# Pool-side drain step ahead of the indirect row gathers in the GRU, GCN and soft-attention phases

A Trainium2 kernel in raw Bass, reviewed for correctness before it was run.

## The reference

~~~python
import numpy as np
import jax
import jax.numpy as jnp
def _softmax(x, axis=-1):
    return jax.nn.softmax(x, axis=axis)
def _gelu(x):
    return jax.nn.gelu(x, approximate=True)
def _silu(x):
    return jax.nn.silu(x)
def _sigmoid(x):
    return jax.nn.sigmoid(x)
def _layernorm(x, axis=-1, eps=1e-05):
    m = jnp.mean(x, axis=axis, keepdims=True)
    v = jnp.var(x, axis=axis, keepdims=True)
    return (x - m) / jnp.sqrt(v + eps)
def _scatter_add(tgt, idx, src, axis=0):
    return tgt.at[idx].add(src)
def _segment_sum(src, seg, n):
    return jax.ops.segment_sum(src, seg, n)
kernel_name = 'mk_gnn_preln_d4_gnn_r8_dc490e'
def setup_inputs(seed: int=0):
    np.random.seed(seed)
    _w = jnp.asarray
    def _rec_inputs():
        import jax
        import jax.numpy as jnp
        _gk = jax.random.key(seed)
        x = -0.000202 + 1 * jax.random.normal(jax.random.fold_in(_gk, 1), (12500, 128), jnp.float32)
        src = jax.random.randint(jax.random.fold_in(_gk, 2), (200000,), 0, 12500, jnp.int32)
        dst = jax.random.randint(jax.random.fold_in(_gk, 3), (200000,), 0, 12500, jnp.int32)
        _o = jnp.argsort(dst, stable=True)
        src = src[_o]
        dst = dst[_o]
        edge_attr_64 = -8.16379e-05 + 0.999858 * jax.random.normal(jax.random.fold_in(_gk, 12), (200000, 64), jnp.float32)
        edge_type_50 = jax.random.randint(jax.random.fold_in(_gk, 14), (200000,), 0, 50, jnp.int32)
        edge_type_9 = jax.random.randint(jax.random.fold_in(_gk, 15), (200000,), 0, 9, jnp.int32)
        return (x, src, dst, edge_attr_64, edge_type_50, edge_type_9)
    x, src, dst, edge_attr_64, edge_type_50, edge_type_9 = _rec_inputs()
    def _L0_gnn_setup():
        import jax, jax.numpy as jnp
        import numpy as np
        NUM_EDGE_TYPES = 8
        HIDDEN = 128
        N_NODES = 6250
        N_EDGES = 75000
        def _gru_cell(x, h, W_ih, W_hh, b_ih, b_hh):
            H = h.shape[-1]
            gi = x @ W_ih.T + b_ih
            gh = h @ W_hh.T + b_hh
            i_r, i_z, i_n = (gi[:, :H], gi[:, H:2 * H], gi[:, 2 * H:])
            h_r, h_z, h_n = (gh[:, :H], gh[:, H:2 * H], gh[:, 2 * H:])
            r = jax.nn.sigmoid(i_r + h_r)
            z = jax.nn.sigmoid(i_z + h_z)
            n = jnp.tanh(i_n + r * h_n)
            return (1.0 - z) * n + z * h
        key = jax.random.key(seed)
        ks = jax.random.split(key, 10)
        H = HIDDEN
        h = jax.random.normal(ks[0], (N_NODES, H), dtype=jnp.float32)
        edge_index = jax.random.randint(ks[1], (2, N_EDGES), 0, N_NODES, dtype=jnp.int32)
        edge_type = jax.random.randint(ks[2], (N_EDGES,), 0, NUM_EDGE_TYPES + 1, dtype=jnp.int32)
        s = 1.0 / np.sqrt(H)
        W_msg = jax.random.uniform(ks[3], (H, H), jnp.float32, -s, s)
        b_msg = jax.random.uniform(ks[4], (H,), jnp.float32, -s, s)
        edge_embed = jax.random.normal(ks[5], (NUM_EDGE_TYPES + 1, H), dtype=jnp.float32)
        W_ih = jax.random.uniform(ks[6], (3 * H, H), jnp.float32, -s, s)
        W_hh = jax.random.uniform(ks[7], (3 * H, H), jnp.float32, -s, s)
        b_ih = jax.random.uniform(ks[8], (3 * H,), jnp.float32, -s, s)
        b_hh = jax.random.uniform(ks[9], (3 * H,), jnp.float32, -s, s)
        return {'h': h, 'edge_index': edge_index, 'edge_type': edge_type, 'num_nodes': N_NODES, 'W_msg': W_msg, 'b_msg': b_msg, 'edge_embed': edge_embed, 'W_ih': W_ih, 'W_hh': W_hh, 'b_ih': b_ih, 'b_hh': b_hh}
    _L0_gnn_all = _L0_gnn_setup()
    _L0_gnn_in = {k: v for k, v in _L0_gnn_all.items() if k in ('W_msg', 'b_msg', 'edge_embed', 'W_ih', 'W_hh', 'b_ih', 'b_hh')}
    del _L0_gnn_all
    def _L1_gnn_setup():
        import jax, jax.numpy as jnp
        import numpy as np
        N_NODES = 12500
        N_EDGES = 400000
        DIM = 128
        LN_EPS = 1e-05
        key = jax.random.key(seed)
        k1, k2, k3, k4 = jax.random.split(key, 4)
        x = jax.random.normal(k1, (N_NODES, DIM), dtype=jnp.float32)
        edge_index = jax.random.randint(k2, (2, N_EDGES), 0, N_NODES, dtype=jnp.int64)
        scale = 1.0 / np.sqrt(DIM)
        W = jax.random.uniform(k3, (DIM, DIM), minval=-scale, maxval=scale, dtype=jnp.float32)
        b = jax.random.uniform(k4, (DIM,), minval=-scale, maxval=scale, dtype=jnp.float32)
        gamma = jnp.ones((DIM,), dtype=jnp.float32)
        beta = jnp.zeros((DIM,), dtype=jnp.float32)
        return {'x': x, 'edge_index': edge_index, 'W': W, 'b': b, 'gamma': gamma, 'beta': beta}
    _L1_gnn_all = _L1_gnn_setup()
    _L1_gnn_in = {k: v for k, v in _L1_gnn_all.items() if k in ('W', 'b', 'gamma', 'beta')}
    del _L1_gnn_all
    def _L2_gnn_setup():
        import jax, jax.numpy as jnp
        import numpy as np
        N_ENT = 2048
        N_REL = 50
        D = 128
        B = 4
        E = 32768
        key = jax.random.key(seed)
        k1, k2, k3, k4, k5, k6 = jax.random.split(key, 6)
        x = jax.random.normal(k1, (N_ENT, D), dtype=jnp.float32)
        bases = jax.random.normal(k2, (B, D, D), dtype=jnp.float32) * 0.05
        comps = jax.random.normal(k3, (N_REL, B), dtype=jnp.float32)
        alpha = jax.random.normal(k4, (N_REL, 1), dtype=jnp.float32)
        edge_index = jax.random.randint(k5, (2, E), 0, N_ENT, dtype=jnp.int64)
        edge_type = jax.random.randint(k6, (E,), 0, N_REL, dtype=jnp.int64)
        return {'x': x, 'bases': bases, 'comps': comps, 'alpha': alpha, 'edge_index': edge_index, 'edge_type': edge_type}
    _L2_gnn_all = _L2_gnn_setup()
    _L2_gnn_in = {k: v for k, v in _L2_gnn_all.items() if k in ('bases', 'comps', 'alpha')}
    del _L2_gnn_all
    def _L3_gnn_setup():
        import jax, jax.numpy as jnp
        import numpy as np
        N_NODES = 12500
        N_EDGES = 200000
        NDIM_IN = 128
        EDIMS = 64
        NDIM_OUT = 128
        NUM_HEADS = 4
        HEAD_DIM = NDIM_OUT // NUM_HEADS
        key = jax.random.key(seed)
        ks = jax.random.split(key, 10)
        in_dim = NDIM_IN + EDIMS
        b1 = float(np.sqrt(6.0 / (in_dim + NDIM_OUT)))
        b2 = float(np.sqrt(6.0 / (NDIM_OUT + NDIM_OUT)))
        bav = float(np.sqrt(6.0 / (NUM_HEADS + HEAD_DIM)))
        return {'nfeats': jax.random.normal(ks[0], (N_NODES, NDIM_IN), dtype=jnp.float32), 'efeats': jax.random.normal(ks[1], (N_EDGES, EDIMS), dtype=jnp.float32), 'src': jax.random.randint(ks[2], (N_EDGES,), 0, N_NODES, dtype=jnp.int32), 'dst': jax.random.randint(ks[3], (N_EDGES,), 0, N_NODES, dtype=jnp.int32), 'W_proj_w': jax.random.uniform(ks[4], (NDIM_OUT, in_dim), jnp.float32, -b1, b1), 'W_proj_b': jnp.zeros((NDIM_OUT,), jnp.float32), 'attn_vec': jax.random.uniform(ks[5], (NUM_HEADS, HEAD_DIM), jnp.float32, -bav, bav), 'W_out_w': jax.random.uniform(ks[6], (NDIM_OUT, NDIM_OUT), jnp.float32, -b2, b2), 'W_out_b': jnp.zeros((NDIM_OUT,), jnp.float32), 'ln_gamma': jnp.ones((NDIM_OUT,), jnp.float32), 'ln_beta': jnp.zeros((NDIM_OUT,), jnp.float32)}
    _L3_gnn_all = _L3_gnn_setup()
    _L3_gnn_in = {k: v for k, v in _L3_gnn_all.items() if k in ('W_proj_w', 'W_proj_b', 'attn_vec', 'W_out_w', 'W_out_b', 'ln_gamma', 'ln_beta')}
    del _L3_gnn_all
    return {'x': x, 'src': src, 'dst': dst, 'edge_attr_64': edge_attr_64, 'edge_type_50': edge_type_50, 'edge_type_9': edge_type_9, 'L0_gnn_W_msg': _L0_gnn_in['W_msg'], 'L0_gnn_b_msg': _L0_gnn_in['b_msg'], 'L0_gnn_edge_embed': _L0_gnn_in['edge_embed'], 'L0_gnn_W_ih': _L0_gnn_in['W_ih'], 'L0_gnn_W_hh': _L0_gnn_in['W_hh'], 'L0_gnn_b_ih': _L0_gnn_in['b_ih'], 'L0_gnn_b_hh': _L0_gnn_in['b_hh'], 'L1_gnn_W': _L1_gnn_in['W'], 'L1_gnn_b': _L1_gnn_in['b'], 'L1_gnn_gamma': _L1_gnn_in['gamma'], 'L1_gnn_beta': _L1_gnn_in['beta'], 'L2_gnn_bases': _L2_gnn_in['bases'], 'L2_gnn_comps': _L2_gnn_in['comps'], 'L2_gnn_alpha': _L2_gnn_in['alpha'], 'L3_gnn_W_proj_w': _L3_gnn_in['W_proj_w'], 'L3_gnn_W_proj_b': _L3_gnn_in['W_proj_b'], 'L3_gnn_attn_vec': _L3_gnn_in['attn_vec'], 'L3_gnn_W_out_w': _L3_gnn_in['W_out_w'], 'L3_gnn_W_out_b': _L3_gnn_in['W_out_b'], 'L3_gnn_ln_gamma': _L3_gnn_in['ln_gamma'], 'L3_gnn_ln_beta': _L3_gnn_in['ln_beta']}
def reference(x, src, dst, edge_attr_64, edge_type_50, edge_type_9, L0_gnn_W_msg, L0_gnn_b_msg, L0_gnn_edge_embed, L0_gnn_W_ih, L0_gnn_W_hh, L0_gnn_b_ih, L0_gnn_b_hh, L1_gnn_W, L1_gnn_b, L1_gnn_gamma, L1_gnn_beta, L2_gnn_bases, L2_gnn_comps, L2_gnn_alpha, L3_gnn_W_proj_w, L3_gnn_W_proj_b, L3_gnn_attn_vec, L3_gnn_W_out_w, L3_gnn_W_out_b, L3_gnn_ln_gamma, L3_gnn_ln_beta):
    import jax
    import jax.numpy as jnp
    def _L0_gnn_ref(h, edge_index, edge_type, num_nodes, W_msg, b_msg, edge_embed, W_ih, W_hh, b_ih, b_hh):
        import jax, jax.numpy as jnp
        import numpy as np
        NUM_EDGE_TYPES = 8
        HIDDEN = 128
        N_NODES = 6250
        N_EDGES = 75000
        def _gru_cell(x, h, W_ih, W_hh, b_ih, b_hh):
            H = h.shape[-1]
            gi = x @ W_ih.T + b_ih
            gh = h @ W_hh.T + b_hh
            i_r, i_z, i_n = (gi[:, :H], gi[:, H:2 * H], gi[:, 2 * H:])
            h_r, h_z, h_n = (gh[:, :H], gh[:, H:2 * H], gh[:, 2 * H:])
            r = jax.nn.sigmoid(i_r + h_r)
            z = jax.nn.sigmoid(i_z + h_z)
            n = jnp.tanh(i_n + r * h_n)
            return (1.0 - z) * n + z * h
        src = edge_index[0]
        dst = edge_index[1]
        src_h = h[src] @ W_msg.T + b_msg
        emb = edge_embed[jnp.clip(edge_type, 0, NUM_EDGE_TYPES)]
        msg = src_h + emb
        messages = jax.ops.segment_sum(msg, dst, num_segments=num_nodes)
        h_new = _gru_cell(messages, h[:num_nodes], W_ih, W_hh, b_ih, b_hh)
        result = jnp.zeros_like(h).at[:num_nodes].set(h_new)
        return result
    def _L1_gnn_ref(x, edge_index, W, b, gamma, beta):
        import jax, jax.numpy as jnp
        import numpy as np
        N_NODES = 12500
        N_EDGES = 400000
        DIM = 128
        LN_EPS = 1e-05
        N = x.shape[0]
        loops = jnp.arange(N, dtype=edge_index.dtype)
        row = jnp.concatenate([edge_index[0], loops])
        col = jnp.concatenate([edge_index[1], loops])
        deg = jax.ops.segment_sum(jnp.ones_like(col, dtype=x.dtype), col, num_segments=N)
        deg_inv_sqrt = jnp.where(deg > 0, jax.lax.rsqrt(jnp.maximum(deg, 1.0)), 0.0)
        norm = deg_inv_sqrt[row] * deg_inv_sqrt[col]
        msg = norm[:, None] * x[row]
        agg = jax.ops.segment_sum(msg, col, num_segments=N)
        out = agg @ W.T + b
        mean = jnp.mean(out, axis=-1, keepdims=True)
        var = jnp.mean(jnp.square(out - mean), axis=-1, keepdims=True)
        out = (out - mean) * jax.lax.rsqrt(var + LN_EPS) * gamma + beta
        return out
    def _L2_gnn_ref(x, bases, comps, alpha, edge_index, edge_type):
        import jax, jax.numpy as jnp
        import numpy as np
        N_ENT = 2048
        N_REL = 50
        D = 128
        B = 4
        E = 32768
        n = x.shape[0]
        row, col = (edge_index[0], edge_index[1])
        ones = jnp.ones(row.shape, x.dtype)
        deg = jax.ops.segment_sum(ones, row, num_segments=n)
        deg_inv = jnp.where(deg > 0, jax.lax.rsqrt(jnp.maximum(deg, 1.0)), 0.0)
        norm = deg_inv[row] * deg_inv[col]
        h_j = x[col]
        c_e = comps[edge_type]
        hj_b = c_e[:, :, None] * h_j[:, None, :]
        msg = jnp.einsum('ebd,bdf->ef', hj_b, bases)
        msg = msg * alpha[edge_type] * norm[:, None]
        out = jax.ops.segment_sum(msg, row, num_segments=n)
        return out
    def _L3_gnn_ref(nfeats, efeats, src, dst, W_proj_w, W_proj_b, attn_vec, W_out_w, W_out_b, ln_gamma, ln_beta):
        import jax, jax.numpy as jnp
        import numpy as np
        N_NODES = 12500
        N_EDGES = 200000
        NDIM_IN = 128
        EDIMS = 64
        NDIM_OUT = 128
        NUM_HEADS = 4
        HEAD_DIM = NDIM_OUT // NUM_HEADS
        N = nfeats.shape[0]
        H, D = attn_vec.shape
        x = jnp.concatenate([nfeats[src], efeats], axis=1)
        x_proj = (x @ W_proj_w.T + W_proj_b).reshape(-1, H, D)
        e = jnp.sum(x_proj * attn_vec, axis=-1)
        emax = jax.ops.segment_max(e, dst, num_segments=N)
        ex = jnp.exp(e - emax[dst])
        denom = jax.ops.segment_sum(ex, dst, num_segments=N)
        alpha = ex / denom[dst]
        m = (x_proj * alpha[:, :, None]).reshape(-1, H * D)
        h_neigh = jax.ops.segment_sum(m, dst, num_segments=N)
        h = jax.nn.relu((h_neigh + nfeats) @ W_out_w.T + W_out_b)
        mu = jnp.mean(h, axis=-1, keepdims=True)
        var = jnp.mean((h - mu) ** 2, axis=-1, keepdims=True)
        return (h - mu) * jax.lax.rsqrt(var + 1e-05) * ln_gamma + ln_beta
    edge_index = jnp.stack([src, dst])
    h = jnp.maximum(_layernorm(x, axis=-1), 0.0)
    x = x + _L0_gnn_ref(h, edge_index, edge_type_9, 12500, L0_gnn_W_msg, L0_gnn_b_msg, L0_gnn_edge_embed, L0_gnn_W_ih, L0_gnn_W_hh, L0_gnn_b_ih, L0_gnn_b_hh)
    h = jnp.maximum(_layernorm(x, axis=-1), 0.0)
    x = x + _L1_gnn_ref(h, edge_index, L1_gnn_W, L1_gnn_b, L1_gnn_gamma, L1_gnn_beta)
    h = jnp.maximum(_layernorm(x, axis=-1), 0.0)
    x = x + _L2_gnn_ref(h, L2_gnn_bases, L2_gnn_comps, L2_gnn_alpha, edge_index, edge_type_50)
    h = jnp.maximum(_layernorm(x, axis=-1), 0.0)
    x = x + _L3_gnn_ref(h, edge_attr_64, src, dst, L3_gnn_W_proj_w, L3_gnn_W_proj_b, L3_gnn_attn_vec, L3_gnn_W_out_w, L3_gnn_W_out_b, L3_gnn_ln_gamma, L3_gnn_ln_beta)
    return x
_drawn_inputs = setup_inputs
def setup_inputs(seed=0):
    import zlib
    import numpy as np
    out = dict(_drawn_inputs(seed))
    spreads = {'L1_gnn_gamma': (1.0, 0.2),
     'L1_gnn_beta': (0.0, 0.1),
     'L3_gnn_W_proj_b': (0.0, 0.1),
     'L3_gnn_W_out_b': (0.0, 0.1),
     'L3_gnn_ln_gamma': (1.0, 0.2),
     'L3_gnn_ln_beta': (0.0, 0.1)}
    factors = {'L0_gnn_b_ih': 6.321, 'L0_gnn_b_hh': 7.879}
    for name, (base, spread) in spreads.items():
        noise = np.random.default_rng([zlib.crc32(name.encode()), seed]).standard_normal(out[name].shape)
        drawn = base * np.exp(spread * noise) if base else spread * noise
        out[name] = jnp.asarray(drawn.astype(out[name].dtype))
    for name, factor in factors.items():
        out[name] = (out[name] * factor).astype(out[name].dtype)
    return out
~~~

## The kernel before

This version passed the check below.

Parts that the change does not touch are left out, as marked.

~~~python
from contextlib import ExitStack
import concourse.bass as bass
from concourse import mybir
P = 128
F = 128
J = 4
GE = P * J
W = 64
U = 4
GB = 8
R = 8
LAG = 2
DEN = 32
IB = 4
SC = 8
AB = 2
B = 2 * SC
Q = 4
COPIES = 4
T9 = 9
T50 = 50
HEADS = 4
HD = F // HEADS
ED = 64
BASES = 4
IDS = 5
EPS = 1e-5
FAR = -1.0e6
BIG = 1.0e30
ALU = mybir.AluOpType
ACT = mybir.ActivationFunctionType
AX_X = mybir.AxisListType.X
# ... lines 33 to 56 left out
WEIGHTS = {
# ... lines 58 to 61 left out
EARLY = ("msg_wT", "ih_wT", "hh_wT", "gcn_wT", "bases", "gate_b", "gcn_b", "gcn_gamma", "gcn_beta", "embed_b", "ones", "node_wT", "proj_b")
# ... lines 63 to 75 left out
def setup_phase(nc, S, a, t):
    NB, NGP, NT, N, TR = S.NB, S.NGP, S.NT, S.N, S.NR // P
# ... lines 78 to 80 left out
    CHUNKS = 4
    cuts = [full_n * q // CHUNKS for q in range(CHUNKS + 1)]
    ends = cuts[:CHUNKS] + [TR]
    with ExitStack() as c:
        sb = lambda n, s, d=F32: c.enter_context(nc.sbuf_tensor(f"setup_{n}", s, d))
        sem = lambda n: c.enter_context(nc.semaphore(n))
# ... lines 87 to 106 left out
        ps_small = c.enter_context(nc.psum_tensor("ps_small", [P, 512], F32))
        ps_base = c.enter_context(nc.psum_tensor("ps_base", [P, 512], F32))
        ps_ones = c.enter_context(nc.psum_tensor("ps_ones", [P, 512], F32))
        ps_t = [c.enter_context(nc.psum_tensor(f"ps_t{k}", [P, J, P], F32)) for k in range(2)]
# ... lines 111 to 124 left out
        ps_w = [c.enter_context(nc.psum_tensor(f"w_ps{k}", [P, 512], F32)) for k in range(2)]
        ps_head = c.enter_context(nc.psum_tensor("w_ps_head", [P, 512], F32))
# ... lines 127 to 529 left out
def sum_gru_phase(nc, S, t):
    NGP, NR, PAIRS = S.NGP, S.NR, S.PAIRS
    both = t["big"]
    HI = S.NT
    with ExitStack() as c:
        sb = lambda n, s, d=F32: c.enter_context(nc.sbuf_tensor(f"L0_{n}", s, d))
        sem = lambda n: c.enter_context(nc.semaphore(f"L0_{n}"))
        ps = lambda n, s=[P, 512]: c.enter_context(nc.psum_tensor(f"L0_{n}", s, F32))
        slot = sb("slot", [P, R, J], I32)
        mark, drained = sb("mark", [1, 1]), sem("drained")
        rows = sb("rows", [P, R, J, F])
        onehot = sb("onehot", [P, U, J, W])
# ... lines 542 to 565 left out
        CA, C, PADS = 6, 21, NR // P - 2 * PAIRS
        block = c.enter_context(nc.Block())
        @block.sync
        def _(sp):
            sp.dma_start(type9[:, :], t["T9"]).then_inc(prep, 16)
            full_n = S.N // P * P
            flat = lambda a: a[0:full_n, :].rearrange("(p n) f -> p (n f)", p=P)
            sp.dma_start(flat(t["X0"]), flat(t["x"])).then_inc(x_copied, 16)
            if full_n < S.N:
                sp.dma_start(t["X0"][full_n:S.N, :], t["x"][full_n:S.N, :]).then_inc(x_copied, 16)
            sp.wait_ge(start, 3)
            if S.N < 2 * PAIRS * P:
                sp.dma_start(t["X0"][S.N:2 * PAIRS * P, :], zeros[0:2 * PAIRS * P - S.N, 0:F]).then_inc(x_copied, 16)
            n = 0
            for k in range(COPIES):
                flat = t["scat"][k].rearrange("(p n) f -> p (n f)", p=P)
                for q in range(16):
                    sp.dma_start(flat[:, q * (S.NR // 16):(q + 1) * (S.NR // 16)], zeros[:, 0:S.NR // 16]).then_inc(cleared, 16)
                    n += 16
            none = zeros[:, 0:F].rearrange("p (n f) -> p n f", f=F)
            for q in range(PADS):
                sp.dma_start(tiles_of(t["H1"], 2 * PAIRS + q, 1), none).then_inc(h_out, 16)
                sp.dma_start(tiles_of(t["X1"], 2 * PAIRS + q, 1), none).then_inc(x_out, 16)
            sp.wait_ge(x_copied, 16 * (1 + (full_n < S.N) + (S.N < 2 * PAIRS * P)))
            def load_turning(m, groups):
                sp.wait_ge(turned, m + 1)
                sp.dma_start(h_a[:, :, :], tiles_of(t["H0"], m * 2, 2)).then_inc(h_in, 16)
            def load_mixing(m, groups):
                sp.wait_ge(dv, m * C + C)
                sp.nop(nofuse=True)
                sp.dma_start(h_b[:, :, :], tiles_of(t["H0"], m * 2, 2)).then_inc(b_in, 16)
                sp.dma_start(x_b[:, :, :], tiles_of(t["X0"], m * 2, 2)).then_inc(b_in, 16)
            def store_x(m, groups):
                sp.wait_ge(dv, m * C + C + 10)
                sp.nop(nofuse=True)
                sp.dma_start(tiles_of(t["X1"], m * 2, 2), x1[:, :, :]).then_inc(x_out, 16)
            def store_h(m, groups):
                sp.wait_ge(acted, m * CA + CA)
                sp.nop(nofuse=True)
                sp.dma_start(tiles_of(t["H1"], m * 2, 2), h1[:, :, :]).then_inc(h_out, 16)
            with_nodes(sp, S, t, [], [(0, load_turning), (4, load_mixing), (12, store_x), (14, store_h)])
            sp.wait_ge(cleared, n)
            sp.wait_ge(x_out, (PAIRS + PADS) * 16)
            sp.wait_ge(h_out, (PAIRS + PADS) * 16)
        @block.gpsimd
        def _(pool):
            def gather(i, r, w, s):
                k = s % R
                if empty(i, w, s):
                    return
                pool.wait_ge(idx_ready, r * GB + s + 1)
                pool.nop(nofuse=True)
                pool.memset(mark[:, :], 0.0).then_inc(drained, 1)
                pool.wait_ge(drained, r * GB + s + 1)
                pool.nop(nofuse=True)
                for j in range(J):
                    pool.indirect_dma_start(rows[:, k, j, :], None, t["H0"],
                                            bass.IndirectOffsetOnAxis(ap=slot[:, k, j:j + 1], axis=0)
                                            ).then_inc(gathered[k], 16)
            with_nodes(pool, S, t, [(0, gather)], [])
        @block.scalar
        def _(act):
            act.sem_inc(copied, 2)
            def give_indices(i, r, w, s):
                act.wait_ge(multiplied, r * GB + s + 1)
                act.activation(slot[:, s % R, :], t["src_i"][:, ds((i * GB + s) * J, J)], ACT.Copy).then_inc(idx_ready, 1)
            def stage_sums(m, groups):
                act.wait_ge(added, groups + 2)
                act.wait_ge(gated, m + 1)
                act.activation(sums[:, :, :], both[:, :, ds(m * (2 * P), 2 * P)], ACT.Copy).then_inc(staged, 1)
            def copy_turned(m, groups):
                act.wait_ge(turned, m + 2)
                act.wait_ge(gated, m + 1)
                act.activation(hT[:, :], ps_h[:, 0:2 * P], ACT.Copy).then_inc(copied, 1)
            def copy_message(m, groups):
                act.wait_ge(messaged, m + 1)
                act.activation(msgT[:, :], ps_msg[:, 0:2 * P], ACT.Copy).then_inc(copied, 1)
            def sigmoids(m, groups):
                act.wait_ge(dv, m * C + C + 2)
                act.activation(rz[:, :, :], gates[:, :, 0:2 * F], ACT.Sigmoid).then_inc(acted, 1)
            def tanhs(m, groups):
                act.wait_ge(dv, m * C + C + 4)
                act.activation(n_out[:, :, :], cand[:, :, :], ACT.Tanh).then_inc(acted, 1)
            def roots(m, groups):
                act.wait_ge(dv, m * C + C + 17)
                act.activation(var[:, :], var[:, :], ACT.Sqrt).then_inc(acted, 1)
                act.activation(deg[:, :], deg[:, :], ACT.Sqrt).then_inc(acted, 1)
            def normed(m, groups):
                act.wait_ge(dv, m * C + 2 * C)
                act.wait_ge(h_out, (m + PADS) * 16)
                for k in range(2):
                    act.activation(h1[:, k, :], x1[:, k, :], ACT.Relu, bias=mean[:, k:k + 1], scale=var[:, k:k + 1]).then_inc(acted, 1)
            with_nodes(act, S, t, [(R, give_indices)],
                       [(0, stage_sums), (1, copy_turned), (2, copy_message), (6, sigmoids), (8, tanhs), (11, roots), (13, normed)])
        @block.vector
        def _(v):
            v.memset(both[:, :, :], 0.0).then_inc(added, 1)
            for k in range(2):
                v.memset(ps_sum[k][:, :], 0.0).then_inc(counts, 1)
            v.memset(none[:, :], 0.0).then_inc(counts, 1)
            v.tensor_copy(ps_columns[:, 0:P], t["iota"][:, :]).then_inc(start, 1)
            v.memset(t["dinv_in"][:, :], 0.0).then_inc(start, 1)
            v.memset(zeros[:, :], 0.0).then_inc(start, 1)
            v.sem_inc(added, 1)
            v.sem_inc(dv, C)
            v.wait_ge(prep, 16)
            v.wait_ge(start, 3)
            def make_hots(i, r, w, s):
# ... lines 674 to 786 left out
def sum_gcn_phase(nc, S, t):
    NGP, NT, NR, PAIRS = S.NGP, S.NT, S.NR, S.PAIRS
    acc = t["big"]
    with ExitStack() as c:
        sb = lambda n, s, d=F32: c.enter_context(nc.sbuf_tensor(f"L1_{n}", s, d))
        sem = lambda n: c.enter_context(nc.semaphore(f"L1_{n}"))
        ps = lambda n: c.enter_context(nc.psum_tensor(f"L1_{n}", [P, 512], F32))
        slot = sb("slot", [P, R, J], I32)
        mark, drained = sb("mark", [1, 1]), sem("drained")
        rows = sb("rows", [P, R, J, F])
        onehot = sb("onehot", [P, U, J, W])
        src_f = sb("src_f", [P, NGP * J])
        before = sb("before", [P, P])
        trash = sb("trash", [P, 1])
        dup, off, idx = sb("dup", [P, NGP * J]), sb("off", [P, NGP * J]), sb("idx", [P, NGP * J], I32)
        id_rows = sb("id_rows", [IDS, GB // IB, IB, GE], BF16)
        types = sb("types", [T50, GB // IB, IB, GE], BF16)
        type_hot, coef = sb("type_hot", [T50, 2, GE], BF16), sb("coef", [3 * BASES, GB // IB, IB, GE], BF16)
        same, same_b = sb("same", [P, J, P]), sb("same_b", [P, J, P])
        ps_sum = [ps(f"sum{k}") for k in range(2)]
        ps_src, ps_coef, ps_columns = ps("ps_src"), ps("ps_coef"), ps("ps_columns")
        PREP = 12
        idx_ready, multiplied, made, added = sem("idx_ready"), sem("multiplied"), sem("made"), sem("added")
        gathered = [sem(f"gathered{k}") for k in range(R)]
        idx_out = sem("idx_out")
        consts, prep, spread, hot, coeffed, copied, dv = (
            sem(n) for n in ("consts", "prep", "spread", "hot", "coeffed", "copied", "dv"))
        ids_in, coef_out = [sem(f"ids_in{k}") for k in range(2)], [sem(f"coef_out{k}") for k in range(2)]
        h_n, x_n, aggs, x2, h2 = sb("h_n", [P, 2, F]), sb("x_n", [P, 2, F]), sb("aggs", [P, 2 * P]), sb("x2", [P, 2, F]), sb("h2", [P, 2, F])
        hT, prod, zeros = sb("hT", [P, 2 * P]), sb("prod", [P, 2, BASES * F]), sb("zeros", [P, 1, BASES * F])
        stats, mean, var, tmp, deg = sb("stats", [P, 2, 6]), sb("mean", [P, 2]), sb("var", [P, 2]), sb("tmp", [P, 2]), sb("deg", [P, NT])
        ps_a, ps_h2, ps_b = ps("ps_a"), ps("ps_h2"), ps("ps_b")
        h_in, x_out, hb_out, degrees = sem("h_in"), sem("x_out"), sem("hb_out"), sem("degrees")
        mixed, based, rooted, finished, node_dv = (sem(n) for n in ("mixed", "based", "rooted", "finished", "node_dv"))
        C, CF, PADS = 30, 5, NR // P - 2 * PAIRS
        block = c.enter_context(nc.Block())
        @block.sync
        def _(sp):
            sp.wait_ge(degrees, 2)
            for q in range(PADS):
                sp.dma_start(tiles_of(t["HB"], 2 * PAIRS + q, 1), zeros[:, :, :]).then_inc(hb_out, 16)
                sp.dma_start(tiles_of(t["X2"], 2 * PAIRS + q, 1), zeros[:, :, 0:F]).then_inc(x_out, 16)
            def load_ids(i, r, w, s):
                if s % IB == 0:
                    k = s // IB
                    sp.wait_ge(spread, r * GB + s + 1)
                    sp.wait_ge(hot, r * GB + s + 1)
                    sp.nop(nofuse=True)
                    sp.dma_start(types[:, k, :, :], bcast(t["rows"][ds(i * GB + s, IB), IDS - 1, :], 0, T50)).then_inc(ids_in[k], 16)
                    sp.dma_start(id_rows[:, k, :, :], t["rows"][ds(i * GB + s, IB), 0:IDS, :].rearrange("a m e -> m a e")
                                 ).then_inc(ids_in[k], 16)
            with_nodes(sp, S, t, [(0, load_ids)], [])
            sp.wait_ge(prep, PREP)
            sp.dma_start(t["IDX"], idx[:, :]).then_inc(idx_out, 16)
            sp.wait_ge(idx_out, 16)
        @block.gpsimd
        def _(pool):
            pool.memset(before[:, :], 1.0).then_inc(consts, 1)
            pool.wait_ge(consts, 1)
            pool.affine_select(out=before[:, :], in_=before[:, :], compare_op=ALU.is_gt, fill=0.0, base=0,
                               pattern=[[-1, P]], channel_multiplier=1).then_inc(consts, 1)
            def gather(i, r, w, s):
                k = s % R
                pool.wait_ge(idx_ready, r * GB + s + 1)
                pool.nop(nofuse=True)
                pool.memset(mark[:, :], 0.0).then_inc(drained, 1)
                pool.wait_ge(drained, r * GB + s + 1)
                pool.nop(nofuse=True)
                for j in range(J):
                    pool.indirect_dma_start(rows[:, k, j, :], None, t["H1"],
                                            bass.IndirectOffsetOnAxis(ap=slot[:, k, j:j + 1], axis=0)
                                            ).then_inc(gathered[k], 16)
            with_nodes(pool, S, t, [(0, gather)], [])
        @block.scalar
        def _(act):
            for k in range(2):
                act.dma_start(coef[:, k, 0, :], t["rows"][0, 0:1, :].broadcast_to([3 * BASES, GE])).then_inc(coef_out[k], 16)
            act.wait_ge(degrees, 3)
            act.activation(deg[:, :], deg[:, :], ACT.Sqrt).then_inc(degrees, 1)
            act.sem_inc(finished, CF)
            def give_indices(i, r, w, s):
                act.wait_ge(multiplied, r * GB + s + 1)
                act.activation(slot[:, s % R, :], t["src_i"][:, ds((i * GB + s) * J, J)], ACT.Copy).then_inc(idx_ready, 1)
            def store_coefficients(i, r, w, s):
                n, k = r * GB + s, s // IB
                act.wait_ge(coeffed, n + 3)
                if s % IB == 0:
                    act.wait_ge(coef_out[k], r * 16 + 16)
                act.activation(coef[:, k, s % IB, :], ps_coef[0:3 * BASES, :], ACT.Copy).then_inc(copied, 1)
                if s % IB == IB - 1:
                    act.wait_ge(copied, n + 2)
                    act.dma_start(t["rows"][ds(i * GB + (s - IB + 1), IB), IDS:, :].rearrange("a m e -> m a e"), coef[:, k, :, :]
                                  ).then_inc(coef_out[k], 16)
            def root_first(m, groups):
                act.wait_ge(node_dv, m * C + C + 12)
                act.activation(var[:, :], var[:, :], ACT.Sqrt).then_inc(rooted, 1)
            def root_second(m, groups):
                act.wait_ge(node_dv, m * C + C + 27)
                act.activation(var[:, :], var[:, :], ACT.Sqrt).then_inc(rooted, 1)
            def normed(m, groups):
                act.wait_ge(node_dv, m * C + 2 * C)
                act.wait_ge(based, m * 3 + 1)
                for k in range(2):
                    act.activation(h2[:, k, :], x2[:, k, :], ACT.Relu, bias=mean[:, k:k + 1], scale=var[:, k:k + 1]).then_inc(finished, 1)
            def copy_turned(m, groups):
                act.wait_ge(based, m * 3 + 4)
                act.activation(hT[:, :], ps_h2[:, 0:2 * P], ACT.Copy).then_inc(finished, 1)
            def copy_first(m, groups):
                act.wait_ge(based, m * 3 + 5)
                act.wait_ge(hb_out, (m + PADS) * 16)
                act.activation(prod[:, 0, :], ps_b[:, :], ACT.Copy).then_inc(finished, 1)
            def copy_second(m, groups):
                act.wait_ge(based, m * 3 + 6)
                act.activation(prod[:, 1, :], ps_b[:, :], ACT.Copy).then_inc(finished, 1)
            def load_nodes(m, groups):
                act.wait_ge(node_dv, m * C + 20)
                act.dma_start(h_n[:, :, :], tiles_of(t["H1"], m * 2, 2)).then_inc(h_in, 16)
                act.dma_start(x_n[:, :, :], tiles_of(t["X1"], m * 2, 2)).then_inc(h_in, 16)
            def store_x(m, groups):
                act.wait_ge(node_dv, m * C + C + 18)
                act.dma_start(tiles_of(t["X2"], m * 2, 2), x2[:, :, :]).then_inc(x_out, 16)
# ... lines 908 to 1015 left out
        def _(pe):
# ... lines 1017 to 1027 left out
            def find_coefficients(i, r, w, s):
                n = r * GB + s
                pe.wait_ge(hot, n + IB + 2)
                pe.wait_ge(copied, n + 1)
                pe.nop(nofuse=True)
                pe.matmul(ps_coef[0:3 * BASES, :], t["relation"][0:T50, :], type_hot[:, s % 2, :], start=True, stop=True).then_inc(coeffed, 1)
            def multiply(i, r, w, s):
# ... lines 1035 to 1065 left out
def relation_project_phase(nc, S, t):
    TURNS, WD, DEPTH, SLOTS = S.NTP // Q, F + HEADS, 3, 3
    extra = S.NR // P - S.NTP
    with ExitStack() as c:
        sb = lambda n, s, d=F32: c.enter_context(nc.sbuf_tensor(f"rel_{n}", s, d))
        sem = lambda n: c.enter_context(nc.semaphore(f"rel_{n}"))
        ps = lambda n, s: c.enter_context(nc.psum_tensor(f"rel_{n}", s, F32))
# ... lines 1073 to 1081 left out
        HALF, C, CA = COPIES // 2, 2 + 2 * Q + 7, Q + 2
        E = C + Q // 2 + 2
# ... lines 1084 to 1168 left out
def relation_phase(nc, S, t):
    NGP, R2, R4 = S.NGP, 2, 4
    ROWS = IDS + 3 * BASES
    real = S.NG
    with ExitStack() as c:
        sb = lambda n, s, d=F32: c.enter_context(nc.sbuf_tensor(f"msg_{n}", s, d))
        sem = lambda n: c.enter_context(nc.semaphore(f"msg_{n}"))
        ps = lambda n, s: c.enter_context(nc.psum_tensor(f"msg_{n}", s, F32))
# ... lines 1177 to 1209 left out
        def _(pool):
# ... lines 1211 to 1215 left out
            def scatter(i, r, w, s):
# ... lines 1217 to 1219 left out
                pool.wait_ge(out_copied, r * U + s + 1 + R2)
                pool.nop(nofuse=True)
                for j in range(J):
                    pool.wait_ge(landed[j], (r * U + s) * 16 + 32)
                    pool.nop(nofuse=True)
                    pool.indirect_dma_start(t["scat"][j], bass.IndirectOffsetOnAxis(ap=idx[:, k, j:j + 1], axis=0),
                                            out[:, k, j, :], None, compute_op=ALU.add).then_inc(landed[j], 16)
# ... lines 1227 to 1316 left out
def wide_logit_phase(nc, S, attr, t):
    full, rest = S.E // GE, S.E % GE
    CA = 7
    with ExitStack() as c:
        sb = lambda n, s, d=F32: c.enter_context(nc.sbuf_tensor(f"log_{n}", s, d))
        given = iter(t["sems"][0:20])
        sem = lambda n: next(given)
        ps = lambda n, s: c.enter_context(nc.psum_tensor(f"log_{n}", s, F32))
# ... lines 1325 to 1367 left out
        def _(pool):
            def gather(i, r, w, s):
                pool.wait_ge(idx_ready, r * U + s + 1)
                pool.nop(nofuse=True)
                for j in range(J):
                    pool.indirect_dma_start(rows[:, s, j, :], None, t["proj"],
# ... lines 1374 to 1480 left out
def wide_attention_phase(nc, S, t):
    H4 = J * HEADS
    with ExitStack() as c:
        sb = lambda n, s, d=F32: c.enter_context(nc.sbuf_tensor(f"att_{n}", s, d))
        given = iter(t["sems"][20:40])
        sem = lambda n: next(given)
        ps = lambda n: [c.enter_context(nc.psum_tensor(f"att_{n}{k}", [P, 512], F32)) for k in range(2)]
# ... lines 1488 to 1495 left out
        ps_most = c.enter_context(nc.psum_tensor("att_ps_most", [P, 512], F32))
        ps_sum = c.enter_context(nc.psum_tensor("att_ps_sum", [P, 512], F32))
# ... lines 1498 to 1505 left out
        def _(sp):
            edges = t["edges"].rearrange("(g p j) f -> g p (j f)", p=P, j=J)
            def load_most(i, r, w, s):
                at = window_start(sp, S, t, i * U + s, w)
                sp.wait_ge(turned, r * U + s + 1)
                sp.nop(nofuse=True)
                sp.dma_start(most[:, s, :], t["MX"][:, ds(at, W)]).then_inc(most_in[s], 16)
                sp.dma_start(dst_row[:, s, :], t["rows"][ds(i * U + s, 1), 0:2, :].rearrange("a m e -> (a m) e")).then_inc(most_in[s], 16)
            def load(i, r, w, s):
                sp.wait_ge(weighed, r * U + s + 1)
                sp.nop(nofuse=True)
                sp.dma_start(xe[:, s, :], edges[ds(i * U + s, 1), :, :].rearrange("a p d -> (a p) d")).then_inc(x_in[s], 16)
            wide_only(sp, S, t, lambda: None, (load, load_most))
# ... lines 1519 to 1589 left out
        def _(pe):
# ... lines 1591 to 1603 left out
            def turn_back(i, r, w, s):
                n = r * U + s
                pe.wait_ge(sum_copied, n + 3)
                pe.wait_ge(added, n * 2 + 4)
                pe.nop(nofuse=True)
                pe.transpose(ps_sum[:, 0:W], by_node[:, s % 2, 0:F], t["ident"][0:W, 0:W])
                pe.transpose(ps_sum[0:HEADS, W:2 * W], by_node[:, s % 2, F:F + HEADS], t["ident"][0:W, 0:W]).then_inc(turned_back, 1)
# ... lines 1611 to 1619 left out
            def turn_keys(i, r, w, s):
                n = r * U + s
                pe.wait_ge(most_in[s], r * 32 + 32)
                pe.wait_ge(keys_made, n + 2)
                pe.nop(nofuse=True)
                pe.transpose(ps_most[0:W, 0:HEADS], most[:, s, :], t["ident"][0:HEADS, 0:HEADS])
                pe.matmul(ps_dst[s % 2][0:W, :], t["select"][0:2, 0, 0:W], dst_row[:, s, :], start=True, stop=True).then_inc(turned, 1)
            wide_only(pe, S, t, before, (turn_keys, find_max, sums, turn_back))
def soft_phase(nc, S, attr, t, y):
    full, rest = S.E // GE, S.E % GE
    SH, FH = SC * HEADS, F + HEADS
    real = S.NG
    with ExitStack() as c:
        sb = lambda n, s, d=F32: c.enter_context(nc.sbuf_tensor(f"soft_{n}", s, d))
        given = iter(t["sems"])
        sem = lambda n: next(given)
        ps = lambda n: c.enter_context(nc.psum_tensor(f"soft_{n}", [P, 512], F32))
# ... lines 1637 to 1643 left out
        since = upto
        mark, drained = sb("mark", [1, 1]), sem("drained")
        start, drop, dropped = sb("start", [SH, 1]), sb("drop", [SH, 1]), sb("dropped", [SH, 1])
        line_from = sb("line_from", [1, SH])
# ... lines 1648 to 1667 left out
        C = 20
# ... lines 1669 to 1676 left out
                    sp.dma_start(breaks[:, k, 0:GE], bcast(t["breaks"][ds(i * B + s, SC), :], 0, HEADS)
                                 ).then_inc(breaks_in[k], 16)
            def load_attributes(i, s):
                if s % AB:
                    return
                k = s // AB % 2
                sp.wait_ge(at_turned, i * B + s + 1)
                if not isinstance(i, int) or i * B + s + AB <= full:
                    sp.dma_start(at_in[:, k, :, :], rows_of[ds(i * B + s, AB), :, :].rearrange("a p d -> p a d")).then_inc(attr_in[k], 16)
                    return
                n, m = i * B + s, rest // J
                parts = [(at_in[:, k, q, :], rows_of[n + q if n + q < full else 0]) for q in range(AB) if n + q != full or not rest]
                if n <= full < n + AB and rest:
                    parts.append((at_in[m:P, k, full - n, :], attr[0:(P - m) * J, :].rearrange("(p j) d -> p (j d)", j=J)))
                    parts.append((at_in[0:m, k, full - n, :], attr[full * GE:S.E, :].rearrange("(p j) d -> p (j d)", j=J)))
                for to, of in parts[:-1]:
                    sp.dma_start(to, of).then_inc(chain_in, 16)
                    others.append(to)
                    sp.wait_ge(chain_in, 16 + 16 * len(others))
                sp.dma_start(*parts[-1]).then_inc(attr_in[k], 16)
            others = []
            def before():
                sp.dma_start(chain_mask[:, :], t["chain"]).then_inc(chain_in, 16)
                sp.wait_ge(chain_in, 16)
                sp.wait_ge(consts, 6 + 1 + J)
            def load_hidden(m):
                sp.wait_ge(node_dv, m * C + 4)
                sp.dma_start(hT[:, :], t["H3T"][:, ds(m * (2 * P), 2 * P)]).then_inc(h_in, 16)
            def load_old(m):
                sp.wait_ge(node_dv, m * C + C)
                sp.dma_start(x3[:, :, :], tiles_of(t["X3"], m * 2, 2)).then_inc(x_in, 16)
            def store(m):
                sp.wait_ge(node_dv, m * C + 2 * C)
                if not isinstance(m, int) or 2 * m + 2 <= full_n:
                    sp.dma_start(tiles_of(y[0:full_n * P, :], m * 2, 2), res[:, :, :]).then_inc(y_out, 16)
                else:
                    if 2 * m < full_n:
                        sp.dma_start(y[2 * m * P:(2 * m + 1) * P, :], res[:, 0, :]).then_inc(y_out, 16)
                    if rest_n:
                        sp.dma_start(y[full_n * P:S.N, :], res[0:rest_n, full_n - 2 * m, :]).then_inc(y_out, 16)
            def after():
                sp.wait_ge(y_out, 16 * (full_n // 2 + full_n % 2 + bool(rest_n)))
            narrow_only(sp, S, t, before, [(20, load_attributes), (12, load_breaks)],
                        [(-4, load_hidden), (2, load_old), (10, store)], after)
        @block.gpsimd
        def _(pool):
            def gather(i, s):
                if isinstance(i, int) and i * B + s >= real:
                    return
                pool.wait_ge(idx_ready, i * B + s + 1)
                pool.wait_ge(x_made, i * B + s + 1 + B - SC)
                pool.nop(nofuse=True)
                pool.memset(mark[:, :], 0.0).then_inc(drained, 1)
                pool.wait_ge(drained, i * B + s + 1)
                pool.nop(nofuse=True)
                for j in range(J):
                    pool.indirect_dma_start(rows[:, s % SC, j, :], None, t["proj"],
                                            bass.IndirectOffsetOnAxis(ap=slot[:, s, j:j + 1], axis=0)
                                            ).then_inc(gathered[s % SC], 16)
            narrow_only(pool, S, t, lambda: None, [(0, gather)])
        @block.scalar
        def _(act):
            def before():
                act.sem_inc(exped, 3)
                act.sem_inc(at_copied, 1)
                act.sem_inc(weight_copied, 1)
            def copy_attributes(i, s):
                n, k = i * B + s, s % 2
                act.wait_ge(at_turned, n + AB + 2)
                act.wait_ge(projected, n + 1)
                act.activation(atT[:, k, :], ps_at[:, k * J * ED:(k + 1) * J * ED], ACT.Copy).then_inc(at_copied, 1)
            def give_indices(i, s):
                act.wait_ge(x_made, i * B + s + 1)
                act.activation(slot[:, s, :], t["src_i"][:, ds((i * B + s) * J, J)], ACT.Copy).then_inc(idx_ready, 1)
            def gather_keys(i, s):
                if s % SC == SC - 1:
                    n, k = i * 2 + s // SC, s // SC
                    act.wait_ge(x_made, i * B + s + 1 + B)
                    act.wait_ge(keys_turned, n + 1)
                    act.activation(keys[:, :, :, :].rearrange("p j h g -> p g j h"), x[:, k * SC:(k + 1) * SC, :, F:FH], ACT.Copy).then_inc(keyed, 1)
            def exps(i, s):
                if s % SC == SC - 1:
                    n = i * 2 + s // SC
                    act.wait_ge(differed, n + 3)
                    act.wait_ge(turned_back, n + 1)
                    act.activation(dropped[:, :], drop[:, :], ACT.Exp).then_inc(exped, 1)
                    act.activation(weightT[:, :], diff[:, :], ACT.Exp).then_inc(exped, 1)
                    act.wait_ge(exped, n * 3 + 5)
                    act.activation(by_group[:, :], of_group[:, :], ACT.Copy, scale=dropped[:, 0:1]).then_inc(exped, 1)
            def copy_weights(i, s):
                if s % SC == SC - 1:
                    n, k = i * 2 + s // SC, s // SC
                    act.wait_ge(turned_back, n + 2)
                    act.wait_ge(summed, n * SC + SC)
                    act.wait_ge(added, n * SC + SC)
                    act.activation(weight[:, k, :, :, :].rearrange("p j h g -> p (j h g)"), ps_weight[k][:, 0:J * SH], ACT.Copy)
                    act.activation(factor[:, k, :, :].rearrange("p a g -> p (a g)"), ps_weight[k][:, J * SH:J * SH + 2 * SC],
                                   ACT.Copy).then_inc(weight_copied, 1)
            def clip(m):
                act.wait_ge(node_dv, m * C + C + 5)
                act.activation(res[:, :, :], res[:, :, :], ACT.Relu).then_inc(rooted, 1)
            def root(m):
                act.wait_ge(node_dv, m * C + C + 14)
                act.activation(var[:, :], var[:, :], ACT.Sqrt).then_inc(rooted, 1)
            narrow_only(act, S, t, before, [(24, give_indices), (16, copy_attributes), (13, gather_keys), (10, exps), (9, copy_weights)],
                        [(5, clip), (7, root)])
        @block.tensor
        def _(pe):
# ... lines 1785 to 1817 left out
            def turn_line(i, s):
                if s % SC == SC - 1:
                    pe.wait_ge(scanned, i * 2 + s // SC + 1)
                    pe.wait_ge(weighed, i * B + s // SC * SC + SC)
                    pe.nop(nofuse=True)
                    pe.transpose(ps_weight[s // SC][0:1, 256:256 + SH], upto[:, GE - 1:GE], t["ident"][0:SH, 0:SH]).then_inc(line_turned, 1)
            def turn_start(i, s):
                if s % SC == SC - 1:
                    pe.wait_ge(lined, i * 2 + s // SC + 1)
                    pe.nop(nofuse=True)
                    pe.transpose(ps_weight[s // SC][0:SH, 384:385], line_from[:, :], t["ident"][0:1, 0:1]).then_inc(started, 1)
            def turn_weights(i, s):
                if s % SC == SC - 1:
                    n, k = i * 2 + s // SC, s // SC
                    pe.wait_ge(exped, n * 3 + 6)
                    pe.nop(nofuse=True)
                    for j in range(J):
                        pe.transpose(ps_weight[k][:, j * SH:(j + 1) * SH], weightT[:, :].rearrange("q (p j) -> q j p", j=J)[:, j, :],
# ... lines 1836 to 1861 left out
        def _(v):
            CH = 6
# ... lines 1864 to 1986 left out
def output_phase(nc, S, t, y):
    TURNS = S.NTP // Q
    full, rest = S.N // P, S.N % P
    acc, den = t["big"][:, 0, :], t["big"][:, 1, :]
    with ExitStack() as c:
        sb = lambda n, s, d=F32: c.enter_context(nc.sbuf_tensor(f"out_{n}", s, d))
        sem = lambda n: c.enter_context(nc.semaphore(f"out_{n}"))
        ps = lambda n, s: c.enter_context(nc.psum_tensor(f"out_{n}", s, F32))
# ... lines 1995 to 2005 left out
        def _(sp):
            wide = sp.value_load(t["wide"][0:1, 0:1], min_val=0, max_val=1)
            with sp.If(wide > 0):
                with sp.Fori(0, TURNS) as i:
                    sp.wait_ge(dv, i * C + C)
                    sp.nop(nofuse=True)
                    sp.dma_start(hT[:, :], t["H3T"][:, ds(i * (Q * P), Q * P)]).then_inc(h_in, 16)
                    sp.wait_ge(dv, i * C + 2 * C)
                    sp.wait_ge(h_in, i * 32 + 16)
                    sp.nop(nofuse=True)
                    sp.dma_start(acc[:, ds(i * (Q * F), Q * F)].rearrange("p (n f) -> p n f", f=F), tiles_of(t["X3"], i * Q, Q)
                                 ).then_inc(h_in, 16)
                    sp.wait_ge(h_in, i * 32 + 32)
                    sp.nop(nofuse=True)
                sp.wait_ge(dv2, TURNS * C2 + C2)
                sp.dma_start(y[0:full * P, :].rearrange("(n p) f -> p n f", p=P), res[:, 0:full, :]).then_inc(stored, 16)
# ... lines 2022 to 2090 left out
NAMES = ["x", "src", "dst", "edge_attr_64", "edge_type_50", "edge_type_9", "L0_gnn_W_msg", "L0_gnn_b_msg",
# ... lines 2092 to 2095 left out
def build_program(nc, a, out, kind="Internal"):
    S = Shapes(a["x"].shape[0], a["src"].shape[0])
    dram = lambda n, s, d=F32: nc.dram_tensor(n, s, d, kind=kind).ap()
# ... lines 2099 to 2115 left out
    with ExitStack() as c:
        sb = lambda n, s, d=F32: c.enter_context(nc.sbuf_tensor(n, s, d))
# ... lines 2118 to 2127 left out
        t["sems"] = [c.enter_context(nc.semaphore(f"edges{k}")) for k in range(41)]
# ... lines 2129 to 2132 left out
        own = lambda n, s, d=F32: early.enter_context(nc.sbuf_tensor(n, s, d))
# ... lines 2134 to 2142 left out
        with nc.sbuf_tensor("sums_a", [P, 2, S.NR], F32) as t["big"]:
            sum_gru_phase(nc, S, t)
        with nc.sbuf_tensor("sums_c", [P, S.NR], F32) as big:
# ... lines 2146 to 2150 left out
        with nc.sbuf_tensor("sums_b", [P, 2, S.NR], F32) as t["big"]:
            with nc.sbuf_tensor("logits", [P, S.NGP * J * HEADS], F32) as t["logits"]:
# ... lines 2153 to 2157 left out
def kernel(**inputs):
# ... lines 2159 to 2164 left out
    for name in NAMES:
        a = _np.ascontiguousarray(inputs[name])
        arrays[f"in_{name}_dram"] = a
        args[name] = nc.dram_tensor(f"in_{name}_dram", a.shape, _mybir.dt.from_np(a.dtype), kind="ExternalInput").ap()
    out = nc.dram_tensor("out_0_dram", args["x"].shape, F32, kind="ExternalOutput").ap()
# ... lines 2170 to 2173 left out
~~~

## The change

Each gather on the Pool queue in the GRU, GCN and soft phases is preceded by a one-element memset whose completion the queue used to await before issuing four indirect DMAs. The change stops the Pool queue from stalling on that completion in the three gather loops, so that the descriptors for a group can be issued as soon as its indices are ready. The index handshake through `idx_ready` and the row handshake through `gathered[k]` stay as they were.

~~~diff
--- before.py
+++ after.py
@@ -615,10 +615,8 @@
                     return
                 pool.wait_ge(idx_ready, r * GB + s + 1)
                 pool.nop(nofuse=True)
                 pool.memset(mark[:, :], 0.0).then_inc(drained, 1)
-                pool.wait_ge(drained, r * GB + s + 1)
-                pool.nop(nofuse=True)
                 for j in range(J):
                     pool.indirect_dma_start(rows[:, k, j, :], None, t["H0"],
                                             bass.IndirectOffsetOnAxis(ap=slot[:, k, j:j + 1], axis=0)
                                             ).then_inc(gathered[k], 16)
@@ -849,10 +847,8 @@
                 k = s % R
                 pool.wait_ge(idx_ready, r * GB + s + 1)
                 pool.nop(nofuse=True)
                 pool.memset(mark[:, :], 0.0).then_inc(drained, 1)
-                pool.wait_ge(drained, r * GB + s + 1)
-                pool.nop(nofuse=True)
                 for j in range(J):
                     pool.indirect_dma_start(rows[:, k, j, :], None, t["H1"],
                                             bass.IndirectOffsetOnAxis(ap=slot[:, k, j:j + 1], axis=0)
                                             ).then_inc(gathered[k], 16)
@@ -1726,10 +1722,8 @@
                 pool.wait_ge(idx_ready, i * B + s + 1)
                 pool.wait_ge(x_made, i * B + s + 1 + B - SC)
                 pool.nop(nofuse=True)
                 pool.memset(mark[:, :], 0.0).then_inc(drained, 1)
-                pool.wait_ge(drained, i * B + s + 1)
-                pool.nop(nofuse=True)
                 for j in range(J):
                     pool.indirect_dma_start(rows[:, s % SC, j, :], None, t["proj"],
                                             bass.IndirectOffsetOnAxis(ap=slot[:, s, j:j + 1], axis=0)
                                             ).then_inc(gathered[s % SC], 16)
~~~

## The check

The check is the build for the chip, then a run in the instruction-level simulator with its race detector on. The run must end, and the outputs must be finite and agree with the reference within bounds. The ways it can end:

A. it passes
B. a data race: two accesses to the same memory (SBUF, PSUM or DRAM) that nothing orders, a PSUM bank conflict among them
C. a semaphore race: a wait that different increments can meet, or an increment or clear that is not ordered with a wait and can change what the wait sees
D. deadlock or hang: instructions wait on each other for ever, whether the build finds the cycle, the simulator stops, or the run times out
E. NaN or inf turns up in an output or on the way
F. wrong values: finite, but they differ from the reference by more than the check allows
G. a read of memory that was never written or still holds another tile's data, or an access out of bounds
H. the build refuses the kernel: no space, an operand or instruction that the hardware rules do not allow, or a check of the builder such as low-precision accumulation
I. the chip stops the program with an error

## The review, before the run

**`slot` (indices).** ACT writes `slot[:, s % R, :]` and increments `idx_ready`. Pool still executes `pool.wait_ge(idx_ready, r * GB + s + 1)` and a `nop` before the DMAs. The removed wait covered only Pool's own memset, so ACT's write still precedes the index read. Rewriting the slot is held back by `act.wait_ge(multiplied, ...)`. Safe.

**`rows` (gather destination).** In the GRU and GCN phases, `idx_ready` is itself granted behind `multiplied`, so slot reuse at distance R=8 is ordered by the matmul that consumed the old rows. In the soft phase `pool.wait_ge(x_made, i * B + s + 1 + B - SC)` remains. Four DMAs of 16 still arrive on each `gathered[k]`. Safe.

**DRAM sources.** `H0`, `H1` and `proj` come from earlier phases, and `drained` never carried that ordering. Safe.

**Semaphore `drained`.** It is still incremented once per executed gather, and now nothing waits on it. No wait can be met by the wrong increment, and no wait can starve, so there is no deadlock here. The last increment is no longer observed by Pool before the phase ends. Reuse of that semaphore, or of the bytes of `mark`, then depends on the drain and barrier at block exit. That code is not shown, so a small risk remains.

**Memory `mark`.** This place deserves the least trust. `mark` is one `[1, 1]` tensor per phase, with no rotation, and every trip runs `pool.memset(mark[:, :], 0.0).then_inc(drained, 1)`.

Before the change, `pool.wait_ge(drained, r * GB + s + 1)` forced memset n to complete before Pool could reach memset n+1. That line was the only direct ordering between two writes of the same four bytes.

With numbers for the first trips of the GRU phase:
- ACT's `give_indices` runs R=8 groups ahead, so `idx_ready` can already be 2 or more when Pool starts.
- Trip 0 waits for 1, issues memset 0 and issues four DMAs without waiting for any of them.
- Trip 1 waits for 2, which is already met, and issues memset 1 to the same address.
- No semaphore wait lies between them that depends on memset 0.

The longer path goes from gather n through `gathered`, the PE multiply, `multiplied` and `idx_ready`. It closes only at distance R, so it orders n against n+8 at best. Neighbouring trips have program order alone. The GCN loop has the same shape. In the soft phase `x_made` has an offset of B-SC=8, which likewise does not tie adjacent trips.

Program order on Pool may or may not satisfy the detector. The Trainium skill's "GPSIMD Engine Reference" says that completion gates only what waits on the instruction's semaphore, and that consecutive Pool instructions are not a barrier. `mark` sits on one partition, hence one Q7 core, so the hardware would write the same zero in order and no value could change.

The kernel shows some reliance on FIFO completion within an engine. The soft phase signals two ACT writes (`weight`, then `factor`) with one increment on the second. That shows completion order, not that a later write starts after an earlier one has landed. Pool's own dependent pair in the GCN phase (`before`: memset, then `affine_select`) is separated by `pool.wait_ge(consts, 1)`. A detector that wants a semaphore edge for overlapping accesses would report memset against memset on `mark`. One that takes same-engine writes as ordered would let the program pass.

**Numerics and initialisation.** `mark` is never read in the code shown, and all arithmetic is unchanged. No wrong values, NaN or unwritten read can follow from it.

**Build.** The edit removes waits and nops only. No operand, shape, tensor or semaphore is added, so space and legality are unchanged.

**DMA pressure.** Without the drain, Pool may run further ahead, but `idx_ready`, and in the soft phase the wait on `x_made`, still bounds it to about R groups. `wide_logit_phase` already issues its gathers without such a drain.

The undecided question is the write-after-write on `mark`. No remaining line orders adjacent trips, and that tips the forecast.

Chances: A 0.39, B 0.51, C 0.04, D 0.02, E 0.01, F 0.01, G 0.01, H 0.005, I 0.005.

Forecast: B

## The result

The version failed with a data race.

~~~text
RaceCondition: Single-core race (core 0)
WRITE(L0_mark) without proper synchronization with prior op WRITE(L0_mark) which is Pool instruction #19, but this WRITE is only synchronized with Pool instructions through #18.
Prior Instruction I-1106 :  PL Memset out=[dt.float32@L0_mark_set:[[1, 1], [1, 1]]] mode=Const constant=0  update:S[L0_drained]++1
Current Instruction I-1123 :  PL Memset out=[dt.float32@L0_mark_set:[[1, 1], [1, 1]]] mode=Const constant=0  update:S[L0_drained]++1
~~~

## The repair

A later version passed the same check. Against the failing version:

~~~diff
--- before.py
+++ after.py
@@ -608,24 +608,26 @@
             sp.wait_ge(x_out, (PAIRS + PADS) * 16)
             sp.wait_ge(h_out, (PAIRS + PADS) * 16)
         @block.gpsimd
         def _(pool):
             def gather(i, r, w, s):
                 k = s % R
                 if empty(i, w, s):
                     return
                 pool.wait_ge(idx_ready, r * GB + s + 1)
+                pool.wait_ge(drained, r * GB + s + 1)
                 pool.nop(nofuse=True)
                 pool.memset(mark[:, :], 0.0).then_inc(drained, 1)
                 for j in range(J):
                     pool.indirect_dma_start(rows[:, k, j, :], None, t["H0"],
                                             bass.IndirectOffsetOnAxis(ap=slot[:, k, j:j + 1], axis=0)
                                             ).then_inc(gathered[k], 16)
+            pool.sem_inc(drained, 1)
             with_nodes(pool, S, t, [(0, gather)], [])
         @block.scalar
         def _(act):
             act.sem_inc(copied, 2)
             def give_indices(i, r, w, s):
                 act.wait_ge(multiplied, r * GB + s + 1)
                 act.activation(slot[:, s % R, :], t["src_i"][:, ds((i * GB + s) * J, J)], ACT.Copy).then_inc(idx_ready, 1)
             def stage_sums(m, groups):
                 act.wait_ge(added, groups + 2)
@@ -840,24 +842,26 @@
         @block.gpsimd
         def _(pool):
             pool.memset(before[:, :], 1.0).then_inc(consts, 1)
             pool.wait_ge(consts, 1)
             pool.affine_select(out=before[:, :], in_=before[:, :], compare_op=ALU.is_gt, fill=0.0, base=0,
                                pattern=[[-1, P]], channel_multiplier=1).then_inc(consts, 1)
             def gather(i, r, w, s):
                 k = s % R
                 pool.wait_ge(idx_ready, r * GB + s + 1)
+                pool.wait_ge(drained, r * GB + s + 1)
                 pool.nop(nofuse=True)
                 pool.memset(mark[:, :], 0.0).then_inc(drained, 1)
                 for j in range(J):
                     pool.indirect_dma_start(rows[:, k, j, :], None, t["H1"],
                                             bass.IndirectOffsetOnAxis(ap=slot[:, k, j:j + 1], axis=0)
                                             ).then_inc(gathered[k], 16)
+            pool.sem_inc(drained, 1)
             with_nodes(pool, S, t, [(0, gather)], [])
         @block.scalar
         def _(act):
             for k in range(2):
                 act.dma_start(coef[:, k, 0, :], t["rows"][0, 0:1, :].broadcast_to([3 * BASES, GE])).then_inc(coef_out[k], 16)
             act.wait_ge(degrees, 3)
             act.activation(deg[:, :], deg[:, :], ACT.Sqrt).then_inc(degrees, 1)
             act.sem_inc(finished, CF)
             def give_indices(i, r, w, s):
@@ -1715,24 +1719,26 @@
             narrow_only(sp, S, t, before, [(20, load_attributes), (12, load_breaks)],
                         [(-4, load_hidden), (2, load_old), (10, store)], after)
         @block.gpsimd
         def _(pool):
             def gather(i, s):
                 if isinstance(i, int) and i * B + s >= real:
                     return
                 pool.wait_ge(idx_ready, i * B + s + 1)
                 pool.wait_ge(x_made, i * B + s + 1 + B - SC)
+                pool.wait_ge(drained, i * B + s + 1)
                 pool.nop(nofuse=True)
                 pool.memset(mark[:, :], 0.0).then_inc(drained, 1)
                 for j in range(J):
                     pool.indirect_dma_start(rows[:, s % SC, j, :], None, t["proj"],
                                             bass.IndirectOffsetOnAxis(ap=slot[:, s, j:j + 1], axis=0)
                                             ).then_inc(gathered[s % SC], 16)
+            pool.sem_inc(drained, 1)
             narrow_only(pool, S, t, lambda: None, [(0, gather)])
         @block.scalar
         def _(act):
             def before():
                 act.sem_inc(exped, 3)
                 act.sem_inc(at_copied, 1)
                 act.sem_inc(weight_copied, 1)
             def copy_attributes(i, s):
                 n, k = i * B + s, s % 2
~~~

## Which parts matter

Each of these was run through the same check:

- only the part of the repair at lines 617 to 617 (from `pool.nop(nofuse=True)`) of the failing version: deadlocked ("DeadlockException: Deadlock detected! / simulate(): machine quiescent with 49 timeline(s) still parked — deadlock: /   core 0 I-1114: parked on SemWait { wait: SyncWait { sync_type: semaphore, id: 160, ant_name: Some("L0_drained"), wait_mode: sem_ge_reg, wait_value: None, wait_reg: Some("Pool_tmp_1110") }, receive_overhead_ns: 8 }")
- the repair without its part at lines 623 to 623 (from `with_nodes(pool, S, t, [(0, gather)], [])`) of the failing version: deadlocked ("DeadlockException: Deadlock detected! / simulate(): machine quiescent with 49 timeline(s) still parked — deadlock: /   core 0 I-1114: parked on SemWait { wait: SyncWait { sync_type: semaphore, id: 160, ant_name: Some("L0_drained"), wait_mode: sem_ge_reg, wait_value: None, wait_reg: Some("Pool_tmp_1110") }, receive_overhead_ns: 8 }")
- the repair without its part at lines 855 to 855 (from `with_nodes(pool, S, t, [(0, gather)], [])`) of the failing version: deadlocked ("DeadlockException: Deadlock detected! / simulate(): machine quiescent with 22 timeline(s) still parked — deadlock: /   core 0 I-4216: parked on SemWait { wait: SyncWait { sync_type: semaphore, id: 205, ant_name: Some("L1_spread"), wait_mode: sem_ge_reg, wait_value: None, wait_reg: Some("SP_tmp_4212") }, receive_overhead_ns: 0 }")
- the repair without its part at lines 1724 to 1724 (from `pool.nop(nofuse=True)`) of the failing version: failed with a data race ("RaceCondition: Single-core race (core 0) / WRITE(soft_mark) without proper synchronization with prior op WRITE(soft_mark) which is Pool instruction #5513, but this WRITE is only synchronized with Pool instructions through #5512. / Prior Instruction I-13722 :  PL Memset out=[dt.float32@soft_mark_set:[[1, 1], [1, 1]]] mode=Const constant=0  update:S[edges0]++1")
- the repair without its part at lines 1730 to 1730 (from `narrow_only(pool, S, t, lambda: None, [(0, gather)])`) of the failing version: deadlocked ("DeadlockException: Deadlock detected! / simulate(): machine quiescent with 23 timeline(s) still parked — deadlock: /   core 0 I-13373: parked on SemWait { wait: SyncWait { sync_type: semaphore, id: 115, ant_name: Some("edges15"), wait_mode: sem_ge_imm, wait_value: Some(9), wait_reg: None }, receive_overhead_ns: 0 }")
- only the part of the repair at lines 623 to 623 (from `with_nodes(pool, S, t, [(0, gather)], [])`) of the failing version: failed with a data race, as before

## Why

**The fault.** Each gather trip on the Pool queue executes `pool.memset(mark[:, :], 0.0).then_inc(drained, 1)`. `mark` is one `[1, 1]` tensor per phase, so every trip writes the same four bytes. Before the change, `pool.wait_ge(drained, r * GB + s + 1)` followed the memset. It kept Pool from reaching the next memset until the previous one had completed. The change deleted that wait and its `nop` in the GRU, GCN and soft phases.

**How the message comes about.** Pool waits for `idx_ready`, issues a memset, then issues four indirect DMAs without waiting for any of them. On the next trip `idx_ready` can already be high enough, because ACT hands out indices several groups ahead. The next memset then writes `mark` with no wait on the previous completion.

The tool names two such memsets on `L0_mark`, I-1106 and I-1123, both with `update:S[L0_drained]++1`. The earlier is Pool instruction #19, and the later is "only synchronized with Pool instructions through #18". The increment on `drained` still happens, but nothing observes it. Program order on one queue did not count as order for the detector.

**The repair.** It puts the wait in front of the memset and adds `pool.sem_inc(drained, 1)` before the loop. Count it out:
- Trip 0 waits for 1, which the seed provides.
- Trip 1 waits for 2, which is the seed plus memset 0.
- Trip n waits for n + 1, which is the seed plus memsets 0 to n−1.

Each memset therefore follows the completion of its predecessor. This is a real ordering edge and so a cure of the race, not a way of hiding it. The old wait between a memset and its own trip's DMAs is not restored, nor is the second `nop`. The passing run shows that the check needs neither.

**What the partial runs decide.**
- The seed alone (line 623) still fails with a race, as before. It orders nothing without a wait.
- The GRU wait alone (line 617), and the full repair without the GRU seed (line 623), both deadlock on `L0_drained`. In Pool's code order the wait stands first and the memset that would increment `drained` stands after it. Pool waits for its own later instruction.
- Without the soft wait (line 1724), the race appears on `soft_mark`, with `update:S[edges0]++1`. The soft phase thus has the fault independently, and with the GRU and GCN parts in place the run got past those phases.
- Without the GCN seed (line 855) or the soft seed (line 1730), the run deadlocks. The printed waiters are on `L1_spread` and `edges15`, not on `drained`. By the code, Pool's wait again precedes its memset, so Pool stops first and these waiters would be downstream. The lines that link them are not all shown.

The repair without only its GCN wait was not run. The code has the same shape there, so the same race on `L1_mark` is the expected result.

**Not involved.** `slot`, `rows`, `gathered`, `idx_ready` and the DRAM tables are untouched by both the change and the repair, and no race message names them.

**Not settled.** The evidence does not say which instruction #18 is or what synchronised Pool through it. It does not tie the two memsets to particular trips.

## On a chip

Probably only the checker objects to this pair of writes: both store 0.0, no shown line reads `mark`, and a `[1, 1]` tensor lies on one partition. By the Trainium skill's "GPSIMD Engine Reference" that partition belongs to one Q7 core, which starts its next instruction after finishing its share of the last. Whether the chip needs the lost wait between a trip's memset and its own DMAs is shown by nothing here.

## The review in hindsight

The review named the fault and chose the right letter. The deciding step was to follow the single unrotated `mark` across adjacent trips with `idx_ready` already at 2, and to conclude that "No semaphore wait lies between them that depends on memset 0." It also saw that the deleted wait was the only direct order between two writes of `mark`, although it looked like a same-trip drain before the DMAs.

One argument, right as an upper bound, could have been tighter. The review let the path through `gathered`, the PE multiply, `multiplied` and `idx_ready` order "n against n+8 at best". That path starts at gather n's DMAs, and after the change these no longer wait for memset n. Reading the changed lines shows that the path carries no completion of the memset by a semaphore, even at distance 8.

It left open whether same-engine order satisfies the detector and so gave A 0.39. It had already quoted the useful precedent, `pool.wait_ge(consts, 1)` between Pool's memset and `affine_select`. That precedent is a write followed by a dependent read and write, so it did not fully settle the write-against-write case. The run did.

## What to carry to other kernels

When a wait is removed, list every order it provided, including the order between one trip and the next on any buffer that is rewritten without rotation. A scratch target that nobody reads still counts: the race detector here reported two Pool writes of the same bytes with only queue order between them. When such a wait is moved, with its threshold unchanged, ahead of the instruction that increments its semaphore, the first trip needs a seed increment. The runs without the seed deadlocked, and the run with only the seed still raced.
